# A change to a kernel

A Trainium2 kernel in Tile for eight cores. Each change is traced through the code before it is run; then its result is given, and at the end why.

## The inputs

From the reference program:

~~~python
kernel_name = 'mk_conv_seq_d2_conv_nchw128_r2_251faa'
~~~

The reference program's inputs, by name, type and shape, before any split over the cores:

~~~text
x: bfloat16 [8, 64, 64, 64]
L0_conv_k_td: bfloat16 [9, 64, 64]
L0_conv_k_dt: bfloat16 [9, 64, 64]
L0_conv_k_lr: bfloat16 [9, 64, 64]
L0_conv_k_rl: bfloat16 [9, 64, 64]
L1_conv_w_fc1: bfloat16 [16, 64]
L1_conv_ln1_w: bfloat16 [16]
L1_conv_ln1_b: bfloat16 [16]
L1_conv_w_fc2: bfloat16 [1600, 16]
L1_conv_ln2_w: bfloat16 [64]
L1_conv_ln2_b: bfloat16 [64]
L1_conv_w_expand: bfloat16 [256, 64]
L1_conv_w_shrink: bfloat16 [64, 256]
L1_conv_grn_gamma: bfloat16 [256]
L1_conv_grn_beta: bfloat16 [256]
~~~

## The kernel

This version passes the check below.

~~~python
import contextlib
from concourse import bass, mybir
from concourse.libnrt import PhysicalAddress, get_dma_mask_from_physical, logical_to_physical_core_id
from concourse.masks import make_identity
F32 = mybir.dt.float32
BF = mybir.dt.bfloat16
ALU = mybir.AluOpType
ACT = mybir.ActivationFunctionType
AX = mybir.AxisListType
CHUNKS = [(256 * j, 256) for j in range(8)]
ORDER = """
A.0.0.0 A.0.0.1 A.0.0.2 A.0.1.0 A.0.1.1 A.0.1.2 Bz.0 A.1.0.0 A.1.0.1 A.1.0.2 A.1.1.0 A.1.1.1 A.1.1.2 Bs.0 Cz.0 Cs.0 u2.0
ve.0 A.2.0.0 Bz.1 A.2.0.1 mx.0 A.2.0.2 pw.0 A.2.1.0 Bs.1 Cz.1 A.2.1.1 Cs.1 A.2.1.2 D.0 u2.1 A.3.0.0 Bz.2 ve.1 A.3.0.1
zn.0 mx.1 A.3.0.2 pw.1 A.3.1.0 A.3.1.1 Cz.2 A.3.1.2 Bz.3 Bs.2 Cs.2 u2.2 ve.2 E.0.0 E.0.1 D.1 GE.0.0 mx.2 GE.0.1 A.4.0.0
A.4.0.1 Cz.3 A.4.0.2 Bs.3 zn.1 Cs.3 A.4.1.0 Sd.0.0.2 A.4.1.1 u2.3 pw.2 Sp.0.1.3 A.4.1.2 E.1.0 ve.3 Sa.0.0.2 Sd.0.1.3
Bz.4 Bs.4 D.2 E.1.1 Cz.4 Cs.4 H.2 GE.1.0 zn.2 mx.3 Sr.0.1.3 u2.4 pw.3 E.2.0 ve.4 GE.1.1 D.3 mx.4 Sd.1.0.0 zn.3 pw.4
E.2.1 GE.2.0 Sp.2.0.5 D.4 E.3.0 H.2 GE.2.1 E.3.1 GE.3.0 GE.3.1 Sd.1.1.0 zn.4 E.4.0 GE.4.0 Sd.2.1.0 E.4.1 Sp.3.1.5 GE.4.1
Sr.2.0.5 Sd.4.0.0 Sd.3.0.2 Sr.3.1.5 Sa.3.0.2 Sa.4.1.1
"""
def input_shard_spec():
    return {"x": (("core_a", "core_b", "hbm"), None, None, None)}
def route(src_rank, arm):
    base = arm.logical - arm.logical % 8
    s = logical_to_physical_core_id(base + src_rank, arm.node_id_4, trn_type="TRN2")
    d = logical_to_physical_core_id(base, arm.node_id_4, trn_type="TRN2")
    return get_dma_mask_from_physical(s, d), PhysicalAddress.from_phys(d, node_id=arm.node_id_4)
def kernel(tc, ins, outs):
    nc = tc.nc
    ins = {k: v[tuple(slice(None) for _ in v.shape)] for k, v in ins.items()}
    out = outs[0][tuple(slice(None) for _ in range(4))]
    x = ins["x"]
    xf = x.rearrange("b c h w -> (b c) (h w)")
    with tc.sbuf_pool(name="main", bufs=1) as P, contextlib.ExitStack() as scope:
        O = P.tile([128, 2048], BF, name="O")
        every = P.tile([128, 7 * 2048], BF, name="every")
        raw = P.tile([128, 4096], BF, name="raw")
        Y = P.tile([128, 64, 36], BF, name="Y")
        Z = P.tile([128, 68, 36], BF, name="Z")
        R = P.tile([128, 32, 64], BF, name="R")
        Q = P.tile([128, 2, 34, 36], BF, name="Q")
        W = {}
        kn = ["L0_conv_k_td", "L0_conv_k_dt", "L0_conv_k_lr", "L0_conv_k_rl"]
        for n in kn:
            W[n] = P.tile([128, 5, 128], BF, name="W" + n)
        def load_w(n, e0, e1):
            k = ins[n].rearrange("t i o -> i t o")
            w = W[n][:].rearrange("p d (e o) -> p (d e) o", e=2)
            e0.dma_start(out=w[0:64, 0:9, :], in_=k)
            e1.dma_start(out=w[64:128, 1:10, :], in_=k)
        def load_x(h0, h1, e0, e1):
            e0.dma_start(out=raw[64:128, h0 * 64:h1 * 64], in_=xf[:, h0 * 64:h1 * 64])
            e1.dma_start(out=raw[0:64, h0 * 64:h1 * 64 - 1], in_=xf[:, h0 * 64 + 1:h1 * 64])
        load_w(kn[0], nc.sync, nc.gpsimd)
        load_x(0, 8, nc.scalar, nc.sync)
        for n in kn:
            nc.vector.memset(W[n][0:64, 4, 64:128], 0.0)
            nc.vector.memset(W[n][64:128, 0, 0:64], 0.0)
        nc.vector.memset(Y[:, :, 0:2], 0.0)
        nc.vector.memset(Y[:, :, 34:36], 0.0)
        load_x(8, 64, nc.sync, nc.scalar)
        nc.gpsimd.memset(Z[:, 2:66, 0:2], 0.0)
        nc.gpsimd.memset(Z[:, 2:66, 34:36], 0.0)
        nc.gpsimd.memset(Z[:, 0:2, :], 0.0)
        nc.gpsimd.memset(Z[:, 66:68, :], 0.0)
        nc.gpsimd.memset(Q[:, :, 0, :], 0.0)
        nc.gpsimd.memset(Q[:, :, 33, :], 0.0)
        fc1 = P.tile([16, 128], BF, name="fc1")
        fst = P.tile([125, 13, 16], BF, name="fst")
        ln1 = P.tile([16, 2], BF, name="ln1")
        ln2 = P.tile([64, 2], BF, name="ln2")
        wex = P.tile([128, 2, 64], BF, name="wex")
        wsh = P.tile([64, 256], BF, name="wsh")
        grn = P.tile([128, 2, 2], BF, name="grn")
        load_w(kn[1], nc.sync, nc.sync)
        f2 = ins["L1_conv_w_fc2"]
        nc.sync.dma_start(out=fst[:, 0:12, :], in_=f2[0:1500].rearrange("(i p) r -> p i r", p=125))
        nc.sync.dma_start(out=fst[0:100, 12, :], in_=f2[1500:1600])
        nc.sync.dma_start(out=wex[:], in_=ins["L1_conv_w_expand"].rearrange("(g p) c -> p g c", p=128))
        nc.sync.dma_start(out=wsh[:], in_=ins["L1_conv_w_shrink"])
        for p in range(2):
            nc.sync.dma_start(out=fc1[:, 64 * p:64 * p + 64], in_=ins["L1_conv_w_fc1"])
        for i, n in enumerate(["L1_conv_ln1_w", "L1_conv_ln1_b"]):
            nc.sync.dma_start(out=ln1[:, i:i + 1], in_=ins[n].rearrange("(c a) -> c a", a=1))
        for i, n in enumerate(["L1_conv_ln2_w", "L1_conv_ln2_b"]):
            nc.sync.dma_start(out=ln2[:, i:i + 1], in_=ins[n].rearrange("(c a) -> c a", a=1))
        for i, n in enumerate(["L1_conv_grn_gamma", "L1_conv_grn_beta"]):
            nc.sync.dma_start(out=grn[:, i, :], in_=ins[n].rearrange("(g c) -> c g", g=2))
        for n in kn[2:]:
            load_w(n, nc.sync, nc.sync)
        ident = P.tile([128, 128], BF, name="ident")
        m32 = P.tile([128, 32], BF, name="m32")
        c16 = P.tile([16, 16], BF, name="c16")
        rep = P.tile([16, 128], BF, name="rep")
        selq = P.tile([128, 4], BF, name="selq")
        bmask = P.tile([128, 128], BF, name="bmask")
        b0m = P.tile([128, 128], BF, name="b0m")
        b1m = P.tile([128, 128], BF, name="b1m")
        ones = P.tile([128, 128], F32, name="ones")
        mhalf = P.tile([128, 8], F32, name="mhalf")
        phalf = P.tile([128, 2], F32, name="phalf")
        f1c = P.tile([128, 128], F32, name="f1c")
        lnr = P.tile([128, 2], F32, name="lnr")
        fcr = P.tile([125, 13, 128], BF, name="fcr")
        Tp = P.tile([128, 64, 7, 7], BF, name="Tp")
        F = P.tile([128, 2, 3, 3, 128], BF, name="F")
        ln2f = P.tile([64, 1], F32, name="ln2f")
        mh = P.tile([64, 2, 128], BF, name="mh")
        weS = P.tile([64, 256], BF, name="weS")
        weT = P.tile([64, 256], BF, name="weT")
        weZ = P.tile([128, 2, 2, 256], BF, name="weZ")
        wsT = P.tile([128, 2, 128], BF, name="wsT")
        be = P.tile([128, 2], F32, name="be")
        bs = P.tile([128, 1], F32, name="bs")
        gam = P.tile([128, 2], F32, name="gam")
        wsg = P.tile([128, 2, 64], BF, name="wsg")
        mean4 = P.tile([128, 128], BF, name="mean4")
        onesb = P.tile([128, 128], BF, name="onesb")
        half = P.tile([128, 1], F32, name="half")
        warm = P.tile([128, 1], BF, name="warm")
        eps = P.tile([128, 1], F32, name="eps")
        nc.gpsimd.memset(eps[:], 1e-6)
        colsum = P.tile([128, 64], F32, name="colsum")
        psum01 = P.tile([128, 1], F32, name="psum01")
        make_identity(nc, ident[:])
        nc.gpsimd.tensor_add(m32[:], ident[:, 0:32], ident[:, 32:64])
        nc.gpsimd.tensor_add(m32[:], m32[:], ident[:, 64:96])
        nc.gpsimd.tensor_add(m32[:], m32[:], ident[:, 96:128])
        nc.gpsimd.tensor_scalar(c16[:], ident[0:16, 0:16], -1.0 / 16, 1.0 / 4096, ALU.add, ALU.mult)
        for t, v in ((selq, 0.0), (bmask, 0.0), (rep, 0.0), (ones, 1.0 / 64), (mean4, 1.0 / 256), (onesb, 1.0 / 64), (half, 0.5e-6), (mhalf, -0.5), (phalf, 0.5), (f1c, 0.0), (fcr, 0.0), (Tp, 0.0), (F, 0.0), (weZ, 0.0)):
            nc.gpsimd.memset(t[:], v)
        for k in range(4):
            s = slice(32 * k, 32 * k + 32)
            nc.gpsimd.memset(selq[s, k:k + 1], 1.0 / 64)
            nc.gpsimd.memset(bmask[s, s], 1.0)
            nc.gpsimd.tensor_copy(rep[:, 32 * k:32 * k + 16], ident[0:16, 0:16])
        for h in range(2):
            nc.gpsimd.tensor_scalar(
                mh[:, h, :].rearrange("p (k c) -> p k c", c=32),
                ident[0:64, 32 * h:32 * h + 32].rearrange("p (k c) -> p k c", k=1).to_broadcast([64, 4, 32]), -1.0 / 64, None, ALU.add)
        def prep(PP):
            for k in range(4):
                nc.gpsimd.tensor_copy(fcr[:, 0:12, 32 * k:32 * k + 16], fst[:, 0:12, :])
                nc.gpsimd.tensor_copy(fcr[0:100, 12, 32 * k:32 * k + 16], fst[0:100, 12, :])
                yield
            t1 = PP.tile([128, 512], F32, name="t1", tag="t")
            nc.tensor.matmul(t1[:, 0:16], fc1[:], c16[:], start=True, stop=True)
            for k in range(4):
                nc.scalar.copy(f1c[:, 32 * k:32 * k + 16], t1[:, 0:16])
            yield
            t1b = PP.tile([128, 512], F32, name="t1b", tag="t")
            nc.tensor.matmul(t1b[:, 0:2], rep[:], ln1[:], start=True, stop=True)
            nc.scalar.copy(lnr[:], t1b[:, 0:2])
            yield
            nc.gpsimd.tensor_scalar(b0m[:], bmask[:], lnr[:, 0:1], None, ALU.mult)
            nc.gpsimd.tensor_scalar(b1m[:], bmask[:], lnr[:, 1:2], None, ALU.mult)
            yield
            for k in range(4):
                tt = PP.tile([128, 512], F32, name="tt", tag="t")
                blocks = range(4 * k, min(4 * k + 4, 13))
                for j in blocks:
                    rows = 125 if j < 12 else 100
                    nc.tensor.matmul(tt[:, 125 * (j - 4 * k):125 * (j - 4 * k) + rows], fcr[0:rows, j, :], ident[0:rows, 0:rows], start=True, stop=True)
                    yield
                nch = 20 if k < 3 else 4
                nc.scalar.copy(Tp[:, 20 * k:20 * k + nch, 1:6, 1:6], tt[:, 0:25 * nch].rearrange("p (c a b) -> p c a b", a=5, b=5))
                yield
            for g in range(2):
                t2 = PP.tile([128, 512], F32, name="t2", tag="t")
                nc.tensor.matmul(t2[0:64, 0:128], wex[:, g, :], ident[:], start=True, stop=True)
                nc.scalar.copy(weT[:, 128 * g:128 * g + 128], t2[0:64, 0:128])
                yield
                t3 = PP.tile([128, 512], F32, name="t3", tag="t")
                nc.tensor.matmul(t3[:, 0:64], wsh[:, 128 * g:128 * g + 128], ident[0:64, 0:64], start=True, stop=True)
                nc.scalar.copy(wsT[:, g, 0:64], t3[:, 0:64])
                nc.scalar.copy(wsT[:, g, 64:128], t3[:, 0:64])
                yield
            nc.scalar.copy(ln2f[:], ln2[:, 0:1])
            nc.scalar.mul(weS[:], weT[:], ln2f[:])
            t4 = PP.tile([128, 512], F32, name="t4", tag="t")
            for g in range(2):
                nc.tensor.matmul(t4[:, g:g + 1], weT[:, 128 * g:128 * g + 128], ln2[:, 1:2], start=True, stop=True)
            nc.scalar.copy(be[:], t4[:, 0:2])
            nc.gpsimd.tensor_copy(gam[:], grn[:, 0, :])
            for g in range(2):
                nc.scalar.mul(wsg[:, g, :], wsT[:, g, 0:64], gam[:, g:g + 1])
            yield
            t5 = PP.tile([128, 512], F32, name="t5", tag="t")
            for g in range(2):
                nc.tensor.matmul(t5[:, 0:1], wsT[:, g, :], grn[:, 1, g:g + 1], start=(g == 0), stop=(g == 1))
            nc.scalar.copy(bs[:], t5[:, 0:1])
            yield
            for h in range(2):
                t6 = PP.tile([128, 512], F32, name="t6", tag="t")
                nc.tensor.matmul(t6[:, 0:256], mh[:, h, :], weS[:], start=True, stop=True)
                for k in range(4):
                    s = slice(32 * k, 32 * k + 32)
                    nc.scalar.copy(weZ[s, k & 1, h, :], t6[s, 0:256])
                    yield
            for k in range(4):
                ph, pw = k >> 1, k & 1
                s = slice(32 * k, 32 * k + 32)
                for dw in range(3):
                    for ow in range(2):
                        b = 2 * (dw - 1) + pw - ow + 2
                        if not 0 <= b <= 4:
                            continue
                        for h in range(2):
                            eng = nc.gpsimd.tensor_copy if h else nc.scalar.copy
                            for oh in range(2):
                                a = 2 * (0 - 1) + ph - oh + 2
                                eng(F[s, h, dw, :, 64 * oh + 32 * ow:64 * oh + 32 * ow + 32],
                                    Tp[s, 32 * h:32 * h + 32, a + 1:a + 6:2, b + 1].rearrange("p c d -> p d c"))
                        yield
            nc.scalar.activation(warm[:], ones[:, 0:1], ACT.Sqrt)
            yield
        hsq = P.tile([128, 1], BF, name="hsq")
        hv = P.tile([128, 1], F32, name="hv")
        L0 = P.tile([128, 128], BF, name="L0")
        L1 = P.tile([128, 128], BF, name="L1")
        epv = P.tile([128, 1], F32, name="epv")
        wc = P.tile([128, 2, 3, 3, 128], BF, name="wc")
        G = P.tile([128, 2, 64, 64], BF, name="G")
        ss = P.tile([128, 2, 10], F32, name="ss")
        nc.gpsimd.memset(ss[:], 0.0)
        with tc.psum_pool(name="pv", bufs=1) as PV:
            hp = PV.tile([128, 16], F32, name="hp", tag="v")
            wps = PV.tile([128, 512], F32, name="wps", tag="rp")
            def junk():
                nc.tensor.matmul(wps[:], W[kn[3]][:, 2, :], Z[:, 2:18, 2:34], start=True, stop=True)
            with tc.psum_pool(name="pscan", bufs=4) as PS, tc.psum_pool(name="pprep", bufs=2) as PP, tc.sbuf_pool(name="kscan", bufs=2) as KS:
                def keep(n, prev, reps=12):
                    nc.tensor.matmul(wps[:, 0:32 * reps], W[n][:, 2, :], prev[:, 2:34].rearrange("p (a m) -> p a m", a=1).to_broadcast([128, reps, 32]), start=True, stop=True)
                def step(n, prev, new, cur, rev, acc=None):
                    ps = PS.tile([128, 32], F32, name="ps")
                    order = list(range(5))
                    if rev:
                        order = order[::-1]
                    for i, d in enumerate(order):
                        nc.tensor.matmul(ps[:], W[n][:, d, :], prev[:, d:d + 32], start=(i == 0), stop=(i == 4))
                    keep(n, prev)
                    kw = {} if acc is None else {"accum_out": acc}
                    nc.vector.scalar_tensor_tensor(out=new, in0=ps[:], scalar=0.0, in1=cur, op0=ALU.max, op1=ALU.add, **kw)
                def rawrow(h):
                    return raw[:, h * 64:h * 64 + 64:2]
                todo = prep(PP)
                nc.vector.tensor_copy(Y[:, 0, 2:34], rawrow(0))
                k = 0
                for h in range(1, 64):
                    step(kn[0], Y[:, h - 1, :], Y[:, h, 2:34], rawrow(h), k & 1)
                    k += 1
                    if h >= 36:
                        next(todo, None)
                def rephase(h):
                    q, m = h & 1, h >> 1
                    for pw in range(2):
                        dst = Z[64 * (1 - q):64 * (1 - q) + 64, 2 + pw:66:2, 2 + m]
                        src = Y[64 * (1 - pw):64 * (1 - pw) + 64, h, 2:34]
                        if pw == q:
                            nc.scalar.copy(dst, src)
                        else:
                            nc.gpsimd.tensor_copy(dst, src)
                rephase(63)
                for h in range(62, -1, -1):
                    step(kn[1], Y[:, h + 1, :], Y[:, h, 2:34], Y[:, h, 2:34], k & 1)
                    k += 1
                    rephase(h)
                cc = scope.enter_context(tc.collective(replica_groups=[list(range(8))], shared_outs=[every[:]], sems=len(CHUNKS)))
                for w in range(1, 64):
                    step(kn[2], Z[:, 1 + w, :], Z[:, 2 + w, 2:34], Z[:, 2 + w, 2:34], k & 1)
                    k += 1
                    next(todo, None)
                for _ in todo:
                    pass
                Rv = R[:].rearrange("p (m e) w -> p e m w", e=2)
                def column(w):
                    if w >= 2:
                        j = KS.tile([128, 32], BF, name="j")
                        nc.scalar.activation(j[:], Z[:, 2 + w, 2:34], ACT.Copy, accum_out=colsum[:, w:w + 1])
                    for b in range(2):
                        for q in range(2):
                            hf = 1 - q
                            dst = Rv[64 * b:64 * b + 64, q, :, w]
                            src = Z[64 * hf:64 * hf + 64, 2 + w, 2 + 16 * b:18 + 16 * b]
                            if b == hf:
                                nc.scalar.copy(dst, src)
                            else:
                                nc.gpsimd.tensor_copy(dst, src)
                column(63)
                for w in range(62, -1, -1):
                    step(kn[3], Z[:, 3 + w, :], Z[:, 2 + w, 2:34], Z[:, 2 + w, 2:34], k & 1, colsum[:, w:w + 1] if w < 2 else None)
                    k += 1
                    if w == 1:
                        nc.vector.tensor_reduce(out=psum01[:], in_=colsum[:, 1:64], axis=AX.X, op=ALU.add)
                    if w >= 1:
                        column(w)
                    if w % 16 == 0:
                        for kb in range(4):
                            ph, pw = kb >> 1, kb & 1
                            for h in range(2):
                                s0 = 64 * (1 - ph) + 32 * h
                                nc.sync.dma_start(out=Q[32 * kb:32 * kb + 32, h, 1 + w // 2:9 + w // 2, :], in_=Z[s0:s0 + 32, 2 + w + pw:18 + w:2, :])
            ms = scope.enter_context(contextlib.ExitStack())
            ms.enter_context(tc.manual_schedule(engines={mybir.EngineType.PE, mybir.EngineType.Activation, mybir.EngineType.DVE, mybir.EngineType.Pool}))
            for i, c in enumerate((psum01[:], colsum[:, 0:1])):
                nc.tensor.matmul(hp[:, 0:1], f1c[:], c, start=(i == 0), stop=(i == 1))
            with tc.psum_pool(name="pz", bufs=2) as PZ, tc.psum_pool(name="pe", bufs=2) as PE_, tc.sbuf_pool(name="wk", bufs=4) as K:
                vp = PZ.tile([128, 2, 256], F32, name="z")
                junk()
                nc.scalar.activation(hsq[:], hp[:, 0:1], ACT.Square)
                nc.vector.tensor_scalar(L0[:], b0m[:], hp[:, 0:1], None, ALU.mult)
                nc.tensor.matmul(vp[:, 0, 0:1], onesb[:], hsq[:], start=True, stop=True)
                junk()
                nc.scalar.activation(hv[:], vp[:, 0, 0:1], ACT.Sqrt, bias=eps[:])
                nc.scalar.activation(warm[:], be[:, 0:1], ACT.Gelu)
                nc.vector.tensor_scalar(L1[:], b1m[:], hv[:], None, ALU.mult)
                parts = [(24, 8), (16, 8), (8, 8), (4, 4), (0, 4)]
                T = [{} for _ in parts]
                def A(k, h, dw):
                    q, nw = parts[k]
                    n = 32 * nw
                    t = T[k]
                    if (h, dw) == (0, 0):
                        t["z"] = PZ.tile([128, 2, 256], F32, name="z")
                    for dh in range(3):
                        nc.tensor.matmul(t["z"][:, h, 0:n].rearrange("p (w m) -> p w m", m=32), wc[:, h, dw, dh, :],
                                         Q[:, h, q + dw:q + dw + nw, 1 + dh:33 + dh], start=(dw == 0 and dh == 0), stop=(dw == 2 and dh == 2))
                def Bz(k):
                    n = 32 * parts[k][1]
                    t = T[k]
                    t["zc"] = K.tile([128, 2, 256], BF, name="zc")
                    nc.scalar.copy(t["zc"][:, :, 0:n], t["z"][:, :, 0:n])
                def Bs(k):
                    n = 32 * parts[k][1]
                    t = T[k]
                    t["sq"] = K.tile([128, 2, 256], BF, name="sq")
                    zc = t["zc"][:, :, 0:n]
                    nc.vector.tensor_mul(t["sq"][:, :, 0:n], zc, zc)
                def stat(k, i, d):
                    v = T[k]["v"]
                    for b in range(parts[k][1] // 4):
                        for h in range(2):
                            nc.tensor.matmul(v[:, i, 4 * b:4 * b + 4], d[:, h, 128 * b:128 * b + 128], selq[:], start=(h == 0), stop=(h == 1))
                def Cz(k):
                    T[k]["v"] = PV.tile([128, 2, 8], F32, name="v", tag="v")
                    stat(k, 1, T[k]["zc"])
                def Cs(k):
                    stat(k, 0, T[k]["sq"])
                def u2(k):
                    t = T[k]
                    t["u2"] = K.tile([128, 8], F32, name="u2")
                    m = parts[k][1]
                    nc.scalar.activation(t["u2"][:, 0:m], t["v"][:, 1, 0:m], ACT.Square)
                def ve(k):
                    t = T[k]
                    t["ve"] = K.tile([128, 8], F32, name="ve")
                    m = parts[k][1]
                    nc.vector.scalar_tensor_tensor(out=t["ve"][:, 0:m], in0=t["v"][:, 0, 0:m], scalar=1.0, in1=t["u2"][:, 0:m], op0=ALU.mult, op1=ALU.subtract)
                def mx(k):
                    t = T[k]
                    m = parts[k][1]
                    nc.gpsimd.tensor_scalar(t["ve"][:, 0:m], t["ve"][:, 0:m], 0.0, epv[:], ALU.max, ALU.add)
                def pw(k):
                    t = T[k]
                    m = parts[k][1]
                    t["rs"] = K.tile([128, 8], BF, name="rs")
                    nc.gpsimd.tensor_tensor(t["rs"][:, 0:m], t["ve"][:, 0:m], mhalf[:, 0:m], ALU.pow)
                def D(k):
                    t = T[k]
                    n = 32 * parts[k][1]
                    rs = t["rs"]
                    rp = PV.tile([128, 256], F32, name="rp", tag="rp")
                    for b in range(n // 128):
                        for j in range(4):
                            nc.tensor.matmul(rp[32 * j:32 * j + 32, 128 * b:128 * b + 128], rs[:, 4 * b + j:4 * b + j + 1].to_broadcast([128, 32]), ident[:], start=True, stop=True)
                    t["rp"] = rp
                def zn(k):
                    t = T[k]
                    n = 32 * parts[k][1]
                    rp = t["rp"]
                    t["zn"] = K.tile([128, 2, 256], BF, name="zn")
                    nc.vector.tensor_mul(t["zn"][:, :, 0:n], rp[:, 0:n].rearrange("p (h f) -> p h f", h=1).to_broadcast([128, 2, n]), t["zc"][:, :, 0:n])
                def E(k, g):
                    t = T[k]
                    nw = parts[k][1]
                    n = 32 * nw
                    t[g] = PE_.tile([128, 2, 512], F32, name="e", tag="e")
                    ev = t[g][:, :, 0:2 * n].rearrange("p h (m w e) -> p h e w m", e=2, w=nw)
                    for pw in range(2):
                        for h in range(2):
                            for ph in range(2):
                                s = slice(64 * ph, 64 * ph + 64)
                                nc.tensor.matmul(ev[:, ph, pw], weZ[s, pw, h, 128 * g:128 * g + 128], t["zn"][s, h, 0:n], start=(h == 0), stop=(h == 1))
                def ws(k):
                    q, nw = parts[k]
                    return slice(2 * q, 2 * q + 2 * nw)
                def GE(k, g):
                    nw = parts[k][1]
                    gv = G[:, g, :, ws(k)].rearrange("p (m e) w -> p e m w", e=2)
                    nc.scalar.activation(gv, T[k][g][:, :, 0:64 * nw].rearrange("p e (m w) -> p e m w", w=2 * nw), ACT.Gelu, bias=be[:, g:g + 1])
                def sums(k, g, m):
                    n = 2 * parts[k][1]
                    first = {0: "d", 1: "a", 2: "d", 3: "d", 4: "a", 5: "p"}[m]
                    if m in (0, 1, 5):
                        todo = [(first, slice(0, 64), k)]
                    else:
                        todo = [(first, slice(0, 32), k), ({2: "a", 3: "p", 4: "p"}[m], slice(32, 64), 5 + k)]
                    return n, {e: (hs, ss[:, g, j:j + 1]) for e, hs, j in todo}
                def Sd(k, g, m):
                    n, w = sums(k, g, m)
                    hs, acc = w["d"]
                    gw = G[:, g, hs, ws(k)]
                    jk = K.tile([128, 64, 16], BF, name="jkd")
                    nc.vector.tensor_tensor_reduce(out=jk[:, hs, 0:n], in0=gw, in1=gw, scale=1.0, scalar=0.0, op0=ALU.mult, op1=ALU.add, accum_out=acc)
                def Sa(k, g, m):
                    n, w = sums(k, g, m)
                    hs, acc = w["a"]
                    jk = K.tile([128, 64, 16], BF, name="jka")
                    nc.scalar.activation(jk[:, hs, 0:n], G[:, g, hs, ws(k)], ACT.Square, accum_out=acc)
                def Sp(k, g, m):
                    n, w = sums(k, g, m)
                    hs, acc = w["p"]
                    c = hs.stop - hs.start
                    T[k]["p", g] = K.tile([128, 1024], BF, name="jkp")
                    gw = G[:, g, hs, ws(k)]
                    nc.gpsimd.tensor_mul(T[k]["p", g][:, 0:c * n].rearrange("p (h w) -> p h w", w=n), gw, gw)
                def Sr(k, g, m):
                    n, w = sums(k, g, m)
                    hs, acc = w["p"]
                    c = (hs.stop - hs.start) * n
                    jk = K.tile([128, 1024], BF, name="jkr")
                    nc.vector.tensor_scalar(jk[:, 0:c], T[k]["p", g][:, 0:c], 1.0, None, ALU.mult, ALU.add, accum_out=acc)
                def H(k):
                    if "h" not in T[0]:
                        T[0]["h"] = PZ.tile([128, 2, 256], F32, name="z")
                    for i in range(k):
                        nc.tensor.matmul(T[0]["h"][:, 0, :], W[kn[3]][:, 2, :], Z[:, 2:10, 2:34], start=True, stop=True)
                kc = K.tile([128, 6, 384], BF, name="kc")
                kps = [None] * 6
                def kp(i, l):
                    if l == 0:
                        if i == 0:
                            e = PE_.tile([128, 2, 512], F32, name="kp", tag="e")
                            kps[0], kps[1] = e[:, 0, 0:384], e[:, 1, 0:384]
                        elif i == 2:
                            kps[i] = PZ.tile([128, 2, 256], F32, name="z")[:].rearrange("p a b -> p (a b)")[:, 0:384]
                        elif i == 3:
                            kps[i] = PE_.tile([128, 2, 512], F32, name="kp", tag="e")[:, 0, 0:384]
                        elif i > 3:
                            kps[i] = PV.tile([128, 512], F32, name="kps", tag=("rp", "v")[i - 4])[:, 0:384]
                    nc.tensor.matmul(kps[i], (L0, L1)[l][:], F[:, i // 3, i % 3].rearrange("p a b -> p (a b)"), start=(l == 0), stop=(l == 1))
                def mask(i, eng, src):
                    eng.tensor_mul(wc[:, i // 3, i % 3].rearrange("p a (k c) -> p (a k) c", c=32),
                                   src.rearrange("p (k c) -> p k c", c=32),
                                   m32[:].rearrange("p (k c) -> p k c", k=1).to_broadcast([128, 12, 32]))
                def direct(i):
                    mask(i, nc.vector, kps[i])
                def staged(i, eng):
                    nc.scalar.copy(kc[:, i, :], kps[i])
                    mask(i, eng, kc[:, i, :])
                for i, l in ((0, 0), (1, 0), (4, 0), (0, 1), (1, 1), (4, 1), (2, 0), (2, 1), (5, 0), (5, 1), (3, 0), (3, 1)):
                    kp(i, l)
                nc.vector.tensor_scalar(epv[:], hv[:], hv[:], 1e-6, ALU.mult, ALU.mult)
                direct(0)
                direct(1)
                staged(4, nc.gpsimd)
                staged(2, nc.vector)
                direct(3)
                staged(5, nc.vector)
                column(0)
                run = {f.__name__: f for f in (A, Bz, Bs, Cz, Cs, u2, ve, mx, pw, D, zn, E, GE, Sd, Sa, Sp, Sr, H)}
                for step_ in ORDER.split():
                    f, *args = step_.split(".")
                    run[f](*map(int, args))
                s2 = P.tile([128, 2], F32, name="s2")
                gx = P.tile([128, 2], BF, name="gx")
                rn = P.tile([128, 1], F32, name="rn")
                wg = P.tile([128, 2, 64], F32, name="wg")
                wf = P.tile([128, 2, 64], BF, name="wf")
                mp = PV.tile([128, 1], F32, name="mp", tag="v")
                nc.tensor.matmul(mp[:], ones[:], half[:], start=True, stop=False)
                H(20)
                nc.vector.tensor_reduce(out=s2[:], in_=ss[:], axis=AX.X, op=ALU.add)
                nc.gpsimd.tensor_tensor(gx[:], s2[:], phalf[:, 0:2], ALU.pow)
                for g in range(2):
                    nc.tensor.matmul(mp[:], mean4[:], gx[:, g:g + 1], start=False, stop=(g == 1))
                nc.vector.tensor_mul(wg[:], wsg[:], gx[:].rearrange("p (g a) -> p g a", a=1).to_broadcast([128, 2, 64]))
                nc.vector.reciprocal(rn[:], mp[:])
                nc.vector.scalar_tensor_tensor(out=wf[:], in0=wg[:], scalar=rn[:], in1=wsT[:, :, 0:64], op0=ALU.mult, op1=ALU.add)
        Gf = G[:].rearrange("p g h w -> p g (h w)")
        Rf = R[:].rearrange("p h w -> p (h w)")
        with tc.psum_pool(name="po", bufs=4) as PO:
            for j, (s0, n) in enumerate(CHUNKS):
                o = PO.tile([128, 512], F32, name="o")
                for b in range(2):
                    for g in range(2):
                        f0 = 2048 * b + s0
                        nc.tensor.matmul(o[64 * b:64 * b + 64, 0:n], wf[:, g, :], Gf[:, g, f0:f0 + n], start=(g == 0), stop=(g == 1))
                nc.vector.scalar_tensor_tensor(out=O[:, s0:s0 + n], in0=o[:, 0:n], scalar=bs[:], in1=Rf[:, s0:s0 + n], op0=ALU.add, op1=ALU.add)
        ms.close()
        ms.enter_context(tc.manual_schedule(engines={mybir.EngineType.SP, mybir.EngineType.Activation, mybir.EngineType.Pool}))
        of = out.rearrange("r c h w -> r c (h w)")
        for arm in tc.SwitchCoreId([mybir.EngineType.Pool, mybir.EngineType.SP, mybir.EngineType.Activation]):
            rank = arm.logical % 8
            if rank:
                mask, pa = route(rank, arm)
                for j, (s0, n) in enumerate(CHUNKS):
                    e0 = 7 * s0 + (rank - 1) * n
                    cc.remote_dma(every[:, e0:e0 + n], O[:, s0:s0 + n], remote_sem=cc.sems[j], pid=pa.pnc, routing_id=pa.rid, dma_engine_mask=mask)
            else:
                cc.wait_entry_barrier(synchronizes=[])
                inc = sum(bin(route(r, arm)[0]).count("1") for r in range(1, 8))
                for j, (s0, n) in enumerate(CHUNKS):
                    cc.wait_inc(cc.sems[j], inc, acquire=[every[:, 7 * s0:7 * (s0 + n)]])
                ob = of.rearrange("r c (b f) -> r b c f", b=2)
                def own(f0, f1, eng):
                    eng.dma_start(out=ob[0, :, :, f0:f1], in_=O[:, f0:f1])
                def others(j):
                    s0, n = CHUNKS[j]
                    for b in range(2):
                        nc.sync.dma_start(
                            out=ob[1:8, b, :, s0:s0 + n].rearrange("r c f -> c r f"),
                            in_=every[64 * b:64 * b + 64, 7 * s0:7 * (s0 + n)].rearrange("p (r f) -> p r f", r=7))
                own(0, 512, nc.scalar)
                own(512, 1280, nc.scalar)
                others(0)
                own(1280, 2048, nc.sync)
                for j in range(1, 8):
                    others(j)
~~~

## The check

Each version is built for the chip and then run in the instruction-level simulator with its race detector on. The run must end, and the outputs must be finite and agree with the reference within bounds. A version can fail by a data race, a semaphore race, a deadlock, NaN or inf, wrong values, a read of memory that it has not written, or a refusal by the build. The simulator fills memory that was never written with NaN and refuses most reads of bytes that still belong to an earlier tile. Tile gives a tile its slot at its first write; tiles of one tag take their slots in the order in which the code first writes them, while other ready work may be reordered; a deadlock over slots is found when the kernel is built.

## Change 1, to the kernel above

~~~diff
--- before.py
+++ after.py
@@ -50,8 +50,8 @@
         def load_x(h0, h1, e0, e1):
             e0.dma_start(out=raw[64:128, h0 * 64:h1 * 64], in_=xf[:, h0 * 64:h1 * 64])
             e1.dma_start(out=raw[0:64, h0 * 64:h1 * 64 - 1], in_=xf[:, h0 * 64 + 1:h1 * 64])
-        load_w(kn[0], nc.sync, nc.gpsimd)
-        load_x(0, 8, nc.scalar, nc.sync)
+        load_w(kn[0], nc.sync, nc.sync)
+        load_x(0, 8, nc.scalar, nc.scalar)
         for n in kn:
             nc.vector.memset(W[n][0:64, 4, 64:128], 0.0)
             nc.vector.memset(W[n][64:128, 0, 0:64], 0.0)
@@ -230,7 +230,7 @@
             with tc.psum_pool(name="pscan", bufs=4) as PS, tc.psum_pool(name="pprep", bufs=2) as PP, tc.sbuf_pool(name="kscan", bufs=2) as KS:
                 def keep(n, prev, reps=12):
                     nc.tensor.matmul(wps[:, 0:32 * reps], W[n][:, 2, :], prev[:, 2:34].rearrange("p (a m) -> p a m", a=1).to_broadcast([128, reps, 32]), start=True, stop=True)
-                def step(n, prev, new, cur, rev, acc=None):
+                def step(n, prev, new, cur, rev, acc=None, split=None):
                     ps = PS.tile([128, 32], F32, name="ps")
                     order = list(range(5))
                     if rev:
@@ -238,12 +238,18 @@
                     for i, d in enumerate(order):
                         nc.tensor.matmul(ps[:], W[n][:, d, :], prev[:, d:d + 32], start=(i == 0), stop=(i == 4))
                     keep(n, prev)
+                    if split is not None:
+                        for pw in range(2):
+                            s = slice(64 * (1 - pw), 64 * (1 - pw) + 64)
+                            nc.vector.scalar_tensor_tensor(out=split[pw], in0=ps[s, :], scalar=0.0, in1=cur[s, :], op0=ALU.max, op1=ALU.add)
+                        return
                     kw = {} if acc is None else {"accum_out": acc}
                     nc.vector.scalar_tensor_tensor(out=new, in0=ps[:], scalar=0.0, in1=cur, op0=ALU.max, op1=ALU.add, **kw)
                 def rawrow(h):
                     return raw[:, h * 64:h * 64 + 64:2]
                 todo = prep(PP)
-                nc.vector.tensor_copy(Y[:, 0, 2:34], rawrow(0))
+                for pw in range(2):
+                    nc.vector.tensor_copy(Y[64 * (1 - pw):64 * (1 - pw) + 64, 0, 2:34], raw[64:128, pw:64:2])
                 k = 0
                 for h in range(1, 64):
                     step(kn[0], Y[:, h - 1, :], Y[:, h, 2:34], rawrow(h), k & 1)
@@ -261,9 +267,11 @@
                             nc.gpsimd.tensor_copy(dst, src)
                 rephase(63)
                 for h in range(62, -1, -1):
-                    step(kn[1], Y[:, h + 1, :], Y[:, h, 2:34], Y[:, h, 2:34], k & 1)
+                    direct_z = [Z[64:128, 2 + pw:66:2, 2] for pw in range(2)] if h == 0 else None
+                    step(kn[1], Y[:, h + 1, :], Y[:, h, 2:34], Y[:, h, 2:34], k & 1, split=direct_z)
                     k += 1
-                    rephase(h)
+                    if h:
+                        rephase(h)
                 cc = scope.enter_context(tc.collective(replica_groups=[list(range(8))], shared_outs=[every[:]], sems=len(CHUNKS)))
                 for w in range(1, 64):
                     step(kn[2], Z[:, 1 + w, :], Z[:, 2 + w, 2:34], Z[:, 2 + w, 2:34], k & 1)
@@ -481,25 +489,39 @@
                 H(20)
                 nc.vector.tensor_reduce(out=s2[:], in_=ss[:], axis=AX.X, op=ALU.add)
                 nc.gpsimd.tensor_tensor(gx[:], s2[:], phalf[:, 0:2], ALU.pow)
-                for g in range(2):
-                    nc.tensor.matmul(mp[:], mean4[:], gx[:, g:g + 1], start=False, stop=(g == 1))
-                nc.vector.tensor_mul(wg[:], wsg[:], gx[:].rearrange("p (g a) -> p g a", a=1).to_broadcast([128, 2, 64]))
-                nc.vector.reciprocal(rn[:], mp[:])
-                nc.vector.scalar_tensor_tensor(out=wf[:], in0=wg[:], scalar=rn[:], in1=wsT[:, :, 0:64], op0=ALU.mult, op1=ALU.add)
+                def grn_tail():
+                    for g in range(2):
+                        nc.tensor.matmul(mp[:], mean4[:], gx[:, g:g + 1], start=False, stop=(g == 1))
+                    nc.vector.tensor_mul(wg[:], wsg[:], gx[:].rearrange("p (g a) -> p g a", a=1).to_broadcast([128, 2, 64]))
+                    nc.vector.reciprocal(rn[:], mp[:])
+                    nc.vector.scalar_tensor_tensor(out=wf[:], in0=wg[:], scalar=rn[:], in1=wsT[:, :, 0:64], op0=ALU.mult, op1=ALU.add)
         Gf = G[:].rearrange("p g h w -> p g (h w)")
         Rf = R[:].rearrange("p h w -> p (h w)")
-        with tc.psum_pool(name="po", bufs=4) as PO:
-            for j, (s0, n) in enumerate(CHUNKS):
-                o = PO.tile([128, 512], F32, name="o")
-                for b in range(2):
-                    for g in range(2):
+        subs = [(0, 128), (128, 128)] + [(256 * j, 256) for j in range(1, 8)]
+        with tc.psum_pool(name="po", bufs=6) as PO:
+            o = {}
+            def resid(i):
+                s0, n = subs[i]
+                o[i] = PO.tile([128, 512], F32, name="o")
+                nc.tensor.matmul(o[i][:, 0:n], ident[:], Rf[:, s0:s0 + n], start=True, stop=False)
+            for i in range(6):
+                resid(i)
+            grn_tail()
+            for i, (s0, n) in enumerate(subs):
+                if i >= 6:
+                    resid(i)
+                for g in range(2):
+                    for b in range(2):
                         f0 = 2048 * b + s0
-                        nc.tensor.matmul(o[64 * b:64 * b + 64, 0:n], wf[:, g, :], Gf[:, g, f0:f0 + n], start=(g == 0), stop=(g == 1))
-                nc.vector.scalar_tensor_tensor(out=O[:, s0:s0 + n], in0=o[:, 0:n], scalar=bs[:], in1=Rf[:, s0:s0 + n], op0=ALU.add, op1=ALU.add)
+                        nc.tensor.matmul(o[i][64 * b:64 * b + 64, 0:n], wf[:, g, :], Gf[:, g, f0:f0 + n], start=False, stop=(g == 1))
+                if i % 2:
+                    nc.scalar.activation(O[:, s0:s0 + n], o[i][:, 0:n], ACT.Identity, bias=bs[:])
+                else:
+                    nc.vector.tensor_scalar(O[:, s0:s0 + n], o[i][:, 0:n], bs[:], None, ALU.add)
         ms.close()
         ms.enter_context(tc.manual_schedule(engines={mybir.EngineType.SP, mybir.EngineType.Activation, mybir.EngineType.Pool}))
         of = out.rearrange("r c h w -> r c (h w)")
-        for arm in tc.SwitchCoreId([mybir.EngineType.Pool, mybir.EngineType.SP, mybir.EngineType.Activation]):
+        for arm in tc.SwitchCoreId([mybir.EngineType.Pool, mybir.EngineType.SP]):
             rank = arm.logical % 8
             if rank:
                 mask, pa = route(rank, arm)
@@ -512,17 +534,13 @@
                 for j, (s0, n) in enumerate(CHUNKS):
                     cc.wait_inc(cc.sems[j], inc, acquire=[every[:, 7 * s0:7 * (s0 + n)]])
                 ob = of.rearrange("r c (b f) -> r b c f", b=2)
-                def own(f0, f1, eng):
-                    eng.dma_start(out=ob[0, :, :, f0:f1], in_=O[:, f0:f1])
                 def others(j):
                     s0, n = CHUNKS[j]
                     for b in range(2):
                         nc.sync.dma_start(
                             out=ob[1:8, b, :, s0:s0 + n].rearrange("r c f -> c r f"),
                             in_=every[64 * b:64 * b + 64, 7 * s0:7 * (s0 + n)].rearrange("p (r f) -> p r f", r=7))
-                own(0, 512, nc.scalar)
-                own(512, 1280, nc.scalar)
-                others(0)
-                own(1280, 2048, nc.sync)
-                for j in range(1, 8):
+                for f0, f1 in ((0, 512), (512, 1280), (1280, 2048)):
+                    nc.sync.dma_start(out=ob[0, :, :, f0:f1], in_=O[:, f0:f1])
+                for j in range(8):
                     others(j)
~~~

### Trace

1. Hunks in order.
- `load_w(kn[0], nc.sync, nc.sync)` and `load_x(0, 8, nc.scalar, nc.scalar)` change issuing queues only (`W`, `raw`).
- `step` gains `split`: two DVE instructions on 64 partitions each, from `ps` halves.
- `Y[:, 0, 2:34]` is filled by two copies, both from `raw[64:128]`.
- At h = 0 of the second scan the result goes to `Z[64:128, 2+pw:66:2, 2]`, and `rephase(0)` is dropped.
- The GRN tail becomes `grn_tail()`, called later. It touches `mp` (pool `pv`, tag `v`), `gx`, `wg`, `rn`, `wf`.
- The output loop has nine `subs`, a pool `po` with bufs 6, a residual matmul by `ident`, and evacuation shared by ACT and DVE.
- The switch loses Activation, and the own-rank DMAs move to sync.

2. Loads. Does the new queue lose an order that was relied on? The two halves of `W` and `raw` are disjoint, and consumers are tied to the tiles by tracked dependencies, not by queue order. Column 511 of `raw[0:64]` stays unwritten by the first load, but `rawrow` reads only even columns (row 7: 448 to 510). No gap opens.

3. First row. Previously partitions 0 to 63 took `raw[0:64, 0:64:2]`, where `raw[0:64, i]` is `xf[i+1]`, so odd columns 1, 3, ..., 63. Now pw = 1 copies `raw[64:128, 1:64:2]` to `Y[0:64]`: the same 32 values. For pw = 0, `raw[64:128, 0:64:2]` goes to `Y[64:128]`, as before. Both source ranges come from the first `load_x` DMA. One SBUF tensor input each, so the two-input quadrant rule does not arise.

4. Direct write to Z. `rephase(0)` had q = 0, m = 0, dst `Z[64:128, 2+pw:66:2, 2]`, src `Y[64*(1-pw)..., 0, 2:34]`. The split writes the same dst from `ps[s]` and `cur[s]` with `s = 64*(1-pw)`. pw = 0: inputs 64 to 127. pw = 1: inputs 0 to 63, output 64 to 127. Shapes are [64, 32] on all three. One input is PSUM and one SBUF, which the Trainium skill allows (at most one tensor input from PSUM), and they start in the same quadrant. Does a later reader want the updated `Y[:, 0]`? After h = 0 nothing reads `Y`; the third scan reads `Z`. Values agree, apart from a bf16 rounding that is the same in `Y` or `Z`.

5. Scope of `mp`. `with tc.psum_pool(name="pv", bufs=1) as PV:` stands at eight spaces. `mp = PV.tile(...)` and `nc.tensor.matmul(mp[:], ones[:], half[:], start=True, stop=False)` are inside it. `Gf = G[:]...` stands at eight spaces again, so `pz`, `pe`, `wk` and also `pv` are closed there. `grn_tail()` is called inside `po`, after `pv` closed. It writes `mp` twice and reads it in `nc.vector.reciprocal(rn[:], mp[:])`. In the version before, these lines ran inside the `with`, so `mp` was finished when `po` opened.

6. Banks. `pv` has tags `v` and `rp`, one buffer each: 2 banks. `pz` has two [128, 2, 256] fp32 slots of 2 KiB: 2 banks. `pe` has two [128, 2, 512] slots of 4 KiB: 4 banks. Together all 8. `po` then needs 6 banks (each [128, 512] fp32 is 2 KiB). If `pv` still counted as open, 2 + 6 = 8 would fit beside it. But `pv` is closed, so its range is free for the new pool. `pv` was opened first and lies at the base of a stack of pools; a pool opened once all are closed would begin at that same base and span six banks, including the `v` bank that holds `mp`. The placement code is not printed, so the overlap is inferred.

7. What follows from the overlap? The release of a tile depends on all its accessors, the last for `mp` being the `reciprocal` in `grn_tail`. The slots of `po` are first written by `resid(0)` to `resid(5)`, in that order. One of those six takes the bank of `mp` and must wait for its release. The PE is under `manual_schedule` in code order, since `ms` is closed only after the loop. PE order is: half matmul, `H(20)`, resid 0 to 5, then `mean4` matmuls on `mp`. The waiting resid stands in front of the `mean4` matmuls; those feed `reciprocal`; `reciprocal` precedes the release; the release precedes that resid. This is a cycle, and no other engine can break it.

8. Could the release instead be taken at the close of the pool? Then resid would overwrite the bank: `start=True` clears its bits and writes the residual, and the later `mean4` matmuls and the `reciprocal` would touch bytes of another tile. That would be a refused access rather than a cycle. If the placement kept `mp`'s bank out of `po`, neither occurs and the order is sound, since resid needs only `R` and `ident`.

9. Remaining places. Accumulation in `o`: resid writes all 128 partitions of columns 0:n with `start=True`, so the bits are set in all four quadrants. The `start=False` matmuls on halves b = 0 and b = 1 then add. i = 0: n = 128; i = 5: columns 1024 to 1279; i = 8: 1792 to 2047; the sum covers 2048. `resid(6)` reuses slot 0 after i = 0's DVE evacuation, whose inputs precede it on PE. `ident.T @ Rf` gives `Rf`, and `bs` is added on ACT or DVE. ACT and DVE read different banks. No fault.

10. Tail of the kernel. Chunk 0 of the remote DMA covers subs 0 and 1, written by DVE and ACT; both are tracked writers of `O`. No instruction in the arms uses `nc.scalar` any more, so dropping Activation from the switch leaves none unserved.

11. Weighing. The scan and arithmetic edits hold up. The late use of `mp` after its pool closed, with six `po` tiles first written before it on an in-order PE, is the serious finding. Forecast: a slot cycle found at build. Next in likelihood are a refused access to `mp`, or a pass if the placement spares that bank.

Verdict before the run: it deadlocks (chance of passing: 24 in 100).

### Result

The version deadlocked.

~~~text
concourse.bass_interp.DeadlockException: Deadlock detected!
Core 0, ins I-3425, BassTilePoolBoundary (release boundary of pool pv) from kernel.py::225 deadlocked waiting for instruction I-3441, InstMatmult from kernel.py::494 to complete in instruction I-3425
Core 0, ins I-3425, BassTilePoolBoundary (release boundary of pool pv) from kernel.py::225 deadlocked waiting for instruction I-3442, InstMatmult from kernel.py::494 to complete in instruction I-3425
Core 0, ins I-3425, BassTilePoolBoundary (release boundary of pool pv) from kernel.py::225 deadlocked waiting for instruction I-3444, InstReciprocal from kernel.py::496 to complete in instruction I-3425
Core 0, ins I-3426, BassTilePoolBoundary (alloc boundary of pool po) from kernel.py::501 deadlocked waiting for instruction I-3425, BassTilePoolBoundary (release boundary of pool pv) from kernel.py::225 to complete in instruction I-3426
Core 0, ins I-3430, InstMatmult from kernel.py::506 deadlocked waiting for instruction I-3426, BassTilePoolBoundary (alloc boundary of pool po) from kernel.py::501 to complete in instruction I-3430
Core 0, ins I-3432, InstMatmult from kernel.py::506 deadlocked waiting for instruction I-3426, BassTilePoolBoundary (alloc boundary of pool po) from kernel.py::501 to complete in instruction I-3432
Core 0, ins I-3432, InstMatmult from kernel.py::506 deadlocked waiting for instruction I-3430, InstMatmult from kernel.py::506 to start in instruction I-3432
Core 0, ins I-3434, InstMatmult from kernel.py::506 deadlo
~~~

## Trying a fix

Step 7 found this cycle. The release boundary I-3425 of `pv` waits for `mean4` matmuls I-3441 and I-3442 and reciprocal I-3444; `po` boundary I-3426 waits for I-3425, and residual matmul I-3430 for I-3426. `grn_tail()` and `po` belong inside `pv`; the message is cut.

~~~diff
--- before.py
+++ after.py
@@ -496,27 +496,27 @@
                     nc.vector.reciprocal(rn[:], mp[:])
                     nc.vector.scalar_tensor_tensor(out=wf[:], in0=wg[:], scalar=rn[:], in1=wsT[:, :, 0:64], op0=ALU.mult, op1=ALU.add)
-        Gf = G[:].rearrange("p g h w -> p g (h w)")
-        Rf = R[:].rearrange("p h w -> p (h w)")
-        subs = [(0, 128), (128, 128)] + [(256 * j, 256) for j in range(1, 8)]
-        with tc.psum_pool(name="po", bufs=6) as PO:
-            o = {}
-            def resid(i):
-                s0, n = subs[i]
-                o[i] = PO.tile([128, 512], F32, name="o")
-                nc.tensor.matmul(o[i][:, 0:n], ident[:], Rf[:, s0:s0 + n], start=True, stop=False)
-            for i in range(6):
-                resid(i)
-            grn_tail()
-            for i, (s0, n) in enumerate(subs):
-                if i >= 6:
+            Gf = G[:].rearrange("p g h w -> p g (h w)")
+            Rf = R[:].rearrange("p h w -> p (h w)")
+            subs = [(0, 128), (128, 128)] + [(256 * j, 256) for j in range(1, 8)]
+            with tc.psum_pool(name="po", bufs=6) as PO:
+                o = {}
+                def resid(i):
+                    s0, n = subs[i]
+                    o[i] = PO.tile([128, 512], F32, name="o")
+                    nc.tensor.matmul(o[i][:, 0:n], ident[:], Rf[:, s0:s0 + n], start=True, stop=False)
+                for i in range(6):
                     resid(i)
-                for g in range(2):
-                    for b in range(2):
-                        f0 = 2048 * b + s0
-                        nc.tensor.matmul(o[i][64 * b:64 * b + 64, 0:n], wf[:, g, :], Gf[:, g, f0:f0 + n], start=False, stop=(g == 1))
-                if i % 2:
-                    nc.scalar.activation(O[:, s0:s0 + n], o[i][:, 0:n], ACT.Identity, bias=bs[:])
-                else:
-                    nc.vector.tensor_scalar(O[:, s0:s0 + n], o[i][:, 0:n], bs[:], None, ALU.add)
+                grn_tail()
+                for i, (s0, n) in enumerate(subs):
+                    if i >= 6:
+                        resid(i)
+                    for g in range(2):
+                        for b in range(2):
+                            f0 = 2048 * b + s0
+                            nc.tensor.matmul(o[i][64 * b:64 * b + 64, 0:n], wf[:, g, :], Gf[:, g, f0:f0 + n], start=False, stop=(g == 1))
+                    if i % 2:
+                        nc.scalar.activation(O[:, s0:s0 + n], o[i][:, 0:n], ACT.Identity, bias=bs[:])
+                    else:
+                        nc.vector.tensor_scalar(O[:, s0:s0 + n], o[i][:, 0:n], bs[:], None, ALU.add)
         ms.close()
         ms.enter_context(tc.manual_schedule(engines={mybir.EngineType.SP, mybir.EngineType.Activation, mybir.EngineType.Pool}))
~~~

The release of `pv` now follows `grn_tail()`, and `po` waits only for pools whose accesses all stand earlier. The two banks of `pv` and six of `po` fill PSUM exactly, so the space total is the new risk. The split writes to `Z`, the mixed-height accumulation and the narrower switch have not yet been proved by a completed run; a fault there could have been hidden, but the trace found none. Chance of passing: 88 in 100.

The patched version passed the check.

The run confirms the longer scope of `pv` and that its two banks fit beside the six of `po`; the patched version was not run on a chip. The patch cures the fault and keeps the six early `resid` matmuls ahead of `grn_tail()`. What it gives up is spare PSUM: no bank stays free through the output loop. The other hunks passed together, and no run tested one alone.

## Why change 1 failed

A pool's release waits for every access to its tiles, including one written after its `with` has ended, and a pool that takes over its space waits for that release. By default the wait is over whole pools. It closes a cycle only because code order on PE, held by `manual_schedule` until `ms.close()`, puts the `resid` matmuls before the `mean4` matmuls. Before the change the `mp` lines stood inside `pv`, ahead of any `po` write.

On a chip. The build stops while the instructions are being ordered, so no program exists and nothing reaches a chip.

The trace in hindsight. The forecast was right, and step 7 decided it, with step 5 supplying the closed pool. Step 7 has the grain wrong: "One of those six takes the bank of `mp` and must wait for its release". The printed message shows the wait on whole pools, so every `resid` matmul stands behind the boundary of `po`. Step 6's overlap was marked as inferred, and the message names no banks. For this build the first doubt of step 8 is settled: late uses delay the release, so no tile of `po` may take the bank of `mp` before them. Sparing the bank of `mp` alone, the escape in step 8, would not by itself lift a wait on the whole pool. The patched version bears out the sum in step 6, "2 + 6 = 8": with `pv` open, `po` fits beside it.

To carry over. When code that uses a tile is moved below the end of its pool's `with`, check whether it must come after an instruction of a later pool that takes over the space, by the code order of an engine held to it or by a data dependency. The later pool waits for the old pool's release, and that release waits for the moved uses.
